# A change to a kernel

A Trainium2 kernel in raw Bass. Each change is traced through the code before it is run; then its result is given, and at the end why.

## The inputs

From the reference program:

~~~python
kernel_name = 'mk_vit_tower_postln_d1_tok_img768_r4_ef3a3f'
~~~

The reference program's inputs, by name, type and shape:

~~~text
x: float32 [32, 3, 64, 64]
L0_tok_W: float32 [192, 768]
L0_tok_b: float32 [192]
L0_attn_in_proj_w: float32 [4, 768, 192]
L0_attn_conv_w: float32 [4, 384, 4]
L0_attn_conv_b: float32 [4, 384]
L0_attn_x_proj_w: float32 [4, 44, 384]
L0_attn_dt_proj_w: float32 [4, 384, 12]
L0_attn_dt_proj_b: float32 [4, 384]
L0_attn_A_log: float32 [4, 384, 16]
L0_attn_D_param: float32 [4, 384]
L0_attn_out_proj_w: float32 [4, 192, 384]
L0_attn_ln_g: float32 [4, 192]
L0_attn_ln_b: float32 [4, 192]
L0_ffn_Wr: float32 [8, 192]
L0_ffn_Wi: float32 [8, 768, 192]
L0_ffn_bi: float32 [8, 768]
L0_ffn_Wo: float32 [8, 192, 768]
L0_ffn_bo: float32 [8, 192]
~~~

## The kernel

This version passes the check below. Parts that the changes do not touch are left out, as marked.

~~~python
import concourse.bass as bass
from concourse import mybir
from contextlib import ExitStack
LAYERS = 4
D = 192
DI = 384
NST = 16
RANK = 12
KCONV = 4
T = 16
B = 32
G = 2
GB = B // G
GT = GB * T
NTOK = B * T
C = DI // 128
DK = D // 2
PATCH = 768
PC = PATCH // 128
EPS = 1e-5
A_LOG_MAX = 80.0
PAIRS = NST // 2
# ... lines 23 to 33 stand in the diff
TC = NTOK // 128
SM_CONVW, SM_CONVB, SM_DTB, SM_DP = 0, 4, 5, 6
SM = 7
def tower_program(nc, patches, tok_w, tok_b, in_w, xp_w, dt_w, out_w, lngb, smalls, a_log,
                  wr, wi, bi, wo, bo, eye, sel, iota8, out):
    fp32 = mybir.dt.float32
    bf16 = mybir.dt.bfloat16
    u32 = mybir.dt.uint32
# ... lines 42 to 48 stand in the diff
        def sb(name, shape, dt=fp32):
            return ctx.enter_context(nc.sbuf_tensor(name, shape, dt))
        def sbs(name, shape, dt=fp32):
            return stack_ctx.enter_context(nc.sbuf_tensor(name, shape, dt))
        def pb(name, shape, dt=fp32):
            return ctx.enter_context(nc.psum_tensor(name, shape, dt))
        def sem(name):
            return ctx.enter_context(nc.semaphore(name))
        ident = sb("ident", [128, 128])
# ... lines 58 to 64 stand in the diff
        bi_sb = sb("bi_sb", [128, E, FC])
        wi_sb = sb("wi_sb", [DK, 2, 2, F])
        wo_sb = sb("wo_sb", [128, 2, FC, D])
# ... lines 68 to 70 left out
        tokw_sb = sbs("tokw_sb", [128, PC, D])
        tokb_sb = sbs("tokb_sb", [128, D])
        sm_sb = sbs("sm_sb", [128, LAYERS, C, SM])
        alog_sb = sbs("alog_sb", [128, LAYERS, C, NST])
# ... lines 75 to 93 stand in the diff
        absx = sbs("absx", [128, C, GT])
        zexp = sbs("zexp", [128, C, GT])
# ... lines 96 to 103 stand in the diff
        dA = sbs("dA", [128, RA, 2 * GT])
        hs = sbs("hs", [128, RH, 2 * GT])
        hC = sbs("hC", [128, RC, 2 * GT])
        Cb = sbs("Cb", [128, RCB, 2 * GT])
        ys = sbs("ys", [128, C, GT])
        yg = sbs("yg", [128, C, GT])
        bst = sbs("bst", [128, 2, 6])
        mv = sbs("mv", [128, 2, 2])
# ... lines 112 to 118 stand in the diff
        psC = pb("psC", [128, 512])
        psS = pb("psS", [128, 512])
        def Y(c):
            return psY[:, c // 2, (c % 2) * GT:(c % 2 + 1) * GT]
        def half(i):
            return psS[:, i * GT:(i + 1) * GT]
        def bt(ap):
            return ap.rearrange("p (b t) -> p b t", t=T)
        ld_const, ld_tok, ld_sm = sem("ld_const"), [sem("ld_tok0"), sem("ld_tok1")], sem("ld_sm")
        ld_pre, ld_post = sem("ld_pre"), sem("ld_post")
        zeros_set, dA_zero, mhalf_set, acap_done = sem("zeros_set"), sem("dA_zero"), sem("mhalf_set"), sem("acap_done")
        sel_done = sem("sel_done")
        ea_done, na_done = sem("ea_done"), sem("na_done")
        tok_mm, tok_done, h0_done = sem("tok_mm"), sem("tok_done"), sem("h0_done")
        xT_mm, xT_done = sem("xT_mm"), sem("xT_done")
        in_mm = sem("in_mm")
        conv0, conv1, conv2, conv3 = sem("conv0"), sem("conv1"), sem("conv2"), sem("conv3")
        z_done, xc_done = sem("z_done"), sem("xc_done")
        xp_mm, dtlow_done, bch = sem("xp_mm"), sem("dtlow_done"), sem("bch")
# ... lines 138 to 145 stand in the diff
                                                       sem("hC_done"), sem("y_mm"))
        y_zero = sem("y_zero")
        ys_done, yg_done, out_mm, bst_done, mv_done = (sem("ys_done"), sem("yg_done"), sem("out_mm"),
                                                       sem("bst_done"), sem("mv_done"))
        vpe_done, rstd_done, resb_done, nrm_done, nrmg_done, x_done = (
            sem("vpe_done"), sem("rstd_done"), sem("resb_done"), sem("nrm_done"), sem("nrmg_done"), sem("x_done"))
        out_done = sem("out_done")
        ld_ffn, ld_wi, ld_wo = sem("ld_ffn"), [sem("ld_wi0"), sem("ld_wi1")], [sem("ld_wo0"), sem("ld_wo1")]
        hsum_done, fst_done, fmv_done = sem("hsum_done"), sem("fst_done"), sem("fmv_done")
        fvpe_done, frstd_done, hh_done = sem("fvpe_done"), sem("frstd_done"), sem("hh_done")
        hT_mm, hT_done, logit_mm = sem("hT_mm"), sem("hT_done"), sem("logit_mm")
        top_done, topi_done, gap_done, egap_done = (sem("top_done"), sem("topi_done"), sem("gap_done"),
                                                    sem("egap_done"))
        topf_done, den_done, w1_done, w2_done = sem("topf_done"), sem("den_done"), sem("w1_done"), sem("w2_done")
        gw_done, gate_done, gateT_mm, gateT_done = (sem("gw_done"), sem("gate_done"), sem("gateT_mm"),
# ... lines 161 to 167 stand in the diff
        with nc.Block() as block:
            @block.sync
            def _(sp):
                sp.dma_start(tokw_sb[:, :, :], tok_w).then_inc(ld_tok[0], 16)
                for j in range(PC):
                    sp.dma_start(pat_sb[:, j, 0:GT], patches[:, j, 0:GT]).then_inc(ld_tok[0], 16)
                sp.dma_start(tokb_sb[:, :], tok_b).then_inc(ld_const, 16)
                sp.dma_start(ident[:, :], eye).then_inc(ld_const, 16)
                sp.dma_start(selc[:, :], sel).then_inc(ld_const, 16)
                sp.dma_start(sm_sb[:, :, :, :], smalls).then_inc(ld_sm, 16)
                sp.dma_start(alog_sb[:, :, :, :], a_log).then_inc(ld_sm, 16)
                sp.dma_start(lngb_sb[:, :, :, :], lngb).then_inc(ld_sm, 16)
                def load_pre(l):
                    if l:
                        sp.wait_ge(dt_mm, 2 * 2 * l)
# ... lines 183 to 190 left out
                for j in range(PC):
                    sp.dma_start(pat_sb[:, j, GT:], patches[:, j, GT:]).then_inc(ld_tok[1], 16)
# ... lines 193 to 204 left out
            def _(pe):
                def tok(g):
# ... lines 207 to 209 left out
                    for j in range(2):
                        lo = g * GT + j * 128
                        for k in range(PC):
# ... lines 213 to 227 stand in the diff
                            mm = pe.matmul(half(h), inw_sb[:, k, (e + h) * 128:(e + h + 1) * 128], xT[:, g, k, :],
                                           start=(k == 0), stop=(k == 1))
                    mm.then_inc(in_mm, 1)
                def pre_a(s, g, l):
                    pe.wait_ge(ld_pre, LDPRE * (l + 1))
                    pe.wait_ge(xT_done, s + 1)
                    in_proj(g, 0)
                def pre_b(s, g):
                    pe.wait_ge(raw_done, C * s + 1)
                    in_proj(g, 2)
                def pre_c(s, g):
                    pe.wait_ge(raw_done, C * s + 2)
                    in_proj(g, 4)
                def x_proj(s, g):
                    pe.wait_ge(xc_done, s + 1)
                    pe.wait_ge(raw_done, C * (s + 1))
                    for c in range(C):
                        mm = pe.matmul(half(0), xpw_sb[:, c, :], xc[:, g, c, :], start=(c == 0), stop=(c == C - 1))
# ... lines 246 to 252 stand in the diff
                def dt_proj_b(s):
                    pe.wait_ge(xdt_done, C * s + 2)
                    pe.matmul(half(0), dtw_sb[:, 256:384], dtlow[:, :], start=True, stop=True).then_inc(dt_mm, 1)
                def out_proj(s, l):
                    pe.wait_ge(yg_done, s + 1)
                    pe.wait_ge(ld_post, LDPOST * (l + 1))
                    pe.wait_ge(xdt_done, C * min(s + 2, RUNS))
                    for j in range(2):
                        for c in range(C):
                            mm = pe.matmul(psS[:, j * D:(j + 1) * D], yg[:, c, j * 128:(j + 1) * 128], outw_sb[:, c, :],
                                           start=(c == 0), stop=(c == C - 1))
                    mm.then_inc(out_mm, 1)
                def broadcast(s, g, p):
# ... lines 266 to 268 left out
                    if p == 0:
                        pe.wait_ge(bcl, s + 1)
                    if n >= 2:
                        pe.wait_ge(mul_done, C * (n - 1))
                    for i in range(2):
                        mm = pe.matmul(psB[:, n % 2, i * GT:(i + 1) * GT], sel_sb[:, 2 * p + i, :], BC[:, g, :],
                                       start=True, stop=True)
                    mm.then_inc(B_mm, 1)
                    if n >= 1:
                        pe.wait_ge(Cb_done, n)
                    for i in range(2):
                        mm = pe.matmul(psC[:, i * GT:(i + 1) * GT], sel_sb[:, NST + 2 * p + i, :], BC[:, g, :],
                                       start=True, stop=True)
                    mm.then_inc(C_mm, 1)
# ... lines 283 to 288 left out
                def y_sum(s, k):
                    n = UNITS * s + k
                    pe.wait_ge(hC_done, n + 1)
                    for i in range(2):
                        mm = pe.matmul(Y(k % C), ident[:, :], hC[:, n % RC, i * GT:(i + 1) * GT],
                                       start=False, stop=(k >= UNITS - C and i == 1), skip_group_check=True)
                    mm.then_inc(y_mm, 1)
# ... lines 296 to 302 stand in the diff
                x_proj(0, 0)
# ... lines 304 to 310 stand in the diff
                        if k < UNITS:
                            if k == 0:
# ... lines 313 to 317 left out
                        if k >= LAG:
                            y_sum(s, k - LAG)
# ... lines 320 to 327 stand in the diff
                                pre_a(q, 1 - g, q // 2)
                            if k == AT_PE['pre_b']:
                                pre_b(q, 1 - g)
                            if k == AT_PE['pre_c']:
                                pre_c(q, 1 - g)
                            if k == AT_PE['x_proj']:
                                x_proj(q, 1 - g)
                            if k == AT_PE['dt_proj_a']:
                                dt_proj_a(q)
# ... lines 337 to 348 stand in the diff
                        act.wait_ge(conv3, C * s)
                        act.wait_ge(z_done, s)
                    act.activation(raw[:, 2 * i:2 * i + 2, :], psS[:, :].rearrange("p (i n) -> p i n", i=2),
                                   ACT.Copy).then_inc(raw_done, 1)
                def conv_last_tap(s, l, c):
# ... lines 354 to 356 left out
                    act.activation(acc[:, c, :], raw[:, c, :], ACT.Identity,
                                   scale=sm_sb[:, l, c, SM_CONVW + 3:SM_CONVW + 4],
                                   bias=sm_sb[:, l, c, SM_CONVB:SM_CONVB + 1]).then_inc(conv0, 1)
                def silus(s, g):
                    act.wait_ge(conv3, C * (s + 1))
# ... lines 362 to 389 stand in the diff
                    n = UNITS * s + k
                    if k == 0:
                        act.wait_ge(dt_done, s + 1)
                    if n >= RA:
                        act.wait_ge(scan_done, n - RA + 1)
                    for i in range(2):
                        st = 2 * p + i
                        a = act.activation(bt(dA[:, n % RA, i * GT:(i + 1) * GT])[:, :, 1:T],
                                           bt(dt[:, g, c, :])[:, :, 1:T], ACT.Exp,
                                           scale=na_sb[:, l, c, st:st + 1])
                    a.then_inc(dA_done, 1)
                def C_copy(s, p):
                    n = PAIRS * s + p
                    act.wait_ge(C_mm, n + 1)
                    if n >= RCB:
                        act.wait_ge(hC_done, C * (n - RCB + 1))
                    act.activation(Cb[:, n % RCB, :], psC[:, :], ACT.Copy).then_inc(Cb_done, 1)
                act.wait_ge(ld_const, 48)
                act.activation(sel_sb[:, :, :], selc[:, :].rearrange("p (n o) -> p n o", o=1)
                               .to_broadcast([128, 2 * NST, 128]), ACT.Copy).then_inc(sel_done, 1)
                act.wait_ge(ld_sm, 48)
                act.wait_ge(acap_done, 1)
# ... lines 412 to 418 stand in the diff
                for c in range(C):
# ... lines 420 to 430 stand in the diff
                    l, g = s // 2, s % 2
                    q = s + 1
                    for k in range(UNITS):
                        if k == 0:
                            C_copy(s, 0)
# ... lines 436 to 445 stand in the diff
                                conv_last_tap(q, ql, 1)
                            if k == AT_ACT['raw_b']:
                                raw_copy(q, 1)
                                conv_last_tap(q, ql, 2)
                            if k == AT_ACT['raw_c']:
                                raw_copy(q, 2)
                            if k == AT_ACT['silus']:
                                silus(q, qg)
                            if k == AT_ACT['x_proj_out']:
                                x_proj_out(q, qg)
                            if k == AT_ACT['dt_bias_a']:
                                dt_bias(q, ql, 0)
                                dt_bias(q, ql, 1)
                            if k == AT_ACT['dt_bias_b']:
                                dt_bias(q, ql, 2)
                            if k == AT_ACT['exp']:
# ... lines 462 to 475 stand in the diff
                        for c in cs:
                            dve.wait_ge([conv0, conv1, conv2][k - 1], C * s + c + 1)
                            av = bt(acc[:, c, :])[:, :, k:T]
# ... lines 479 to 513 stand in the diff
                    p, c = k // C, k % C
                    n = UNITS * s + k
# ... lines 516 to 521 left out
                    dve.tensor_tensor(psD[:, n % 2, :].rearrange("p (i n) -> p i n", i=2),
                                      u[:, g, c:c + 1, :].to_broadcast([128, 2, GT]),
                                      psB[:, (PAIRS * s + p) % 2, :].rearrange("p (i n) -> p i n", i=2),
                                      ALU.mult).then_inc(mul_done, 1)
                def scan(s, k):
# ... lines 527 to 529 left out
                    if n >= RH:
                        dve.wait_ge(hC_done, n - RH + 1)
                    dve.tensor_tensor_scan(hs[:, n % RH, :], dA[:, n % RA, :], psD[:, n % 2, :], 0.0,
                                           ALU.mult, ALU.add).then_inc(scan_done, 1)
                def gate_a(s, l, g):
                    dve.wait_ge(y_mm, UNITS * (s + 1))
                    for c in range(C):
                        dve.scalar_tensor_tensor(ys[:, c, :], xc[:, g, c, :], sm_sb[:, l, c, SM_DP:SM_DP + 1], Y(c),
                                                 ALU.mult, ALU.add).then_inc(ys_done, 1)
                def gate_b(s, g):
# ... lines 540 to 542 left out
                    dve.tensor_tensor(yg[:, :, :], ys[:, :, :], sz[:, g, :, :], ALU.mult).then_inc(yg_done, 1)
                def norm_stats(s):
                    dve.wait_ge(out_mm, s + 1)
                    for j in range(2):
                        dve.bn_stats(bst[:, j, :], psS[:, j * D:(j + 1) * D]).then_inc(bst_done, 1)
# ... lines 548 to 564 stand in the diff
                dve.wait_ge(ld_sm, 48)
                dve.tensor_scalar(acap_sb[:, :, :, :], alog_sb[:, :, :, :], A_LOG_MAX, None,
                                  ALU.min).then_inc(acap_done, 1)
# ... lines 568 to 578 stand in the diff
                    q = s + 1
                    ql, qg = q // 2, q % 2
                    mul(s, g, 0)
                    for k in range(UNITS):
# ... lines 583 to 585 left out
                        if s > 0:
                            pl = (s - 1) // 2
                            if k == AT_DVE['gate']:
                                gate_a(s - 1, pl, 1 - g)
                                gate_b(s - 1, 1 - g)
# ... lines 591 to 631 stand in the diff
                        pool.wait_ge(lpa, s)
                    pool.tensor_tensor(rest[:, :, :], zexp[:, :, :], wm1[:, :, :], ALU.subtract).then_inc(rest_done, 1)
                def times_C(s, k):
# ... lines 635 to 639 left out
                    if n >= RC:
                        pool.wait_ge(y_mm, n - RC + 1)
                    pool.tensor_tensor(hC[:, n % RC, :], hs[:, n % RH, :], Cb[:, (PAIRS * s + p) % RCB, :],
# ... lines 643 to 648 stand in the diff
                    for k in range(UNITS):
                        times_C(s, k)
# ... lines 651 to 660 stand in the diff
        fmv = sb("fmv", [128, TC, 2])
        fvpe = sb("fvpe", [128, TC])
        frstd = sb("frstd", [128, TC])
        hh = sb("hh", [128, TC, D])
        hT = sb("hT", [DK, 2, NTOK])
        hT_hi, hT_lo = sb("hT_hi", [DK, 2, NTOK], fp32r), sb("hT_lo", [DK, 2, NTOK], fp32r)
        wi_hi, wi_lo = sb("wi_hi", [DK, 2, 2, F], fp32r), sb("wi_lo", [DK, 2, 2, F], fp32r)
        wo_hi, wo_lo = sb("wo_hi", [128, 2, FC, D], fp32r), sb("wo_lo", [128, 2, FC, D], fp32r)
        top = sb("top", [128, TC, 8])
        topi = sb("topi", [128, TC, 8], u32)
        topf = sb("topf", [128, TC, 8])
# ... lines 672 to 677 left out
        gate = sb("gate", [128, TC, E])
        gateT = sb("gateT", [E, NTOK])
        RG = 4
# ... lines 681 to 685 left out
        RU = len(up)
# ... lines 687 to 692 left out
        with nc.Block() as block:
            @block.sync
            def _(sp):
# ... lines 696 to 700 left out
                sp.wait_ge(fin_done, TC)
                sp.dma_start(out.rearrange("(j p) d -> p j d", p=128), fout[:, :, :]).then_inc(out_done, 16)
# ... lines 703 to 708 stand in the diff
                        mm = pe.transpose(psB[0:DK, k, j * 128:(j + 1) * 128], hh[:, j, k * DK:(k + 1) * DK],
                                          ident[:, :])
                    mm.then_inc(hT_mm, 1)
                pe.wait_ge(hT_done, 2)
                pe.wait_ge(ld_ffn, 64)
                for j in range(TC):
                    for k in range(2):
                        mm = pe.matmul(psC[:, j * E:(j + 1) * E], hT[:, k, j * 128:(j + 1) * 128], wr_sb[:, k, :],
                                       start=(k == 0), stop=(k == 1))
                mm.then_inc(logit_mm, 1)
                def up_proj(m):
# ... lines 720 to 727 left out
                    for k in range(2):
                        for a, b in PARTS:
                            mm = pe.matmul(up[m % RU], (wi_hi, wi_lo)[a][:, e % 2, k, f * 128:(f + 1) * 128],
                                           (hT_hi, hT_lo)[b][:, k, :], start=(i == 0), stop=(i == 5))
                            i += 1
                    mm.then_inc(up_mm, 1)
                def down_proj(m):
# ... lines 735 to 743 left out
                    for j in range(TC):
                        for i, (a, b) in enumerate(PARTS):
                            mm = pe.matmul(down(e, j), (hg_hi, hg_lo)[a][:, m % RG, j * 128:(j + 1) * 128],
# ... lines 747 to 753 left out
                for j in range(TC):
                    mm = pe.transpose(psS[0:E, j * 128:(j + 1) * 128], gate[:, j, :], ident[:, :])
                mm.then_inc(gateT_mm, 1)
                pe.wait_ge(gateT_done, 1)
                for j in range(TC):
                    mm = pe.matmul(down(1, j), gateT[:, j * 128:(j + 1) * 128], bo_sb[:, :], start=True, stop=True)
# ... lines 760 to 766 left out
            def _(act):
# ... lines 768 to 772 left out
                def gelu(m):
# ... lines 774 to 777 left out
                    act.activation(hg[:, m % RG, :], up[m % RU], ACT.Gelu, bias=bi_sb[:, e, f:f + 1]).then_inc(gelu_done, 1)
                def hidden_hi(m):
# ... lines 780 to 782 left out
                    act.activation(hg_hi[:, m % RG, :], hg[:, m % RG, :], ACT.Copy).then_inc(hghi_done, 1)
# ... lines 784 to 787 left out
                act.activation(gateT[:, :], psS[0:E, :], ACT.Copy).then_inc(gateT_done, 1)
# ... lines 789 to 793 left out
            def _(dve):
                def split_weights(e):
                    sl = e % 2
                    for n, (w, hi, lo, ld, done) in enumerate(((wi_sb, wi_hi, wi_lo, ld_wi, wi_split),
# ... lines 798 to 801 left out
                        dve.tensor_copy(hi[:, sl, :, :], w[:, sl, :, :]).then_inc(done, 1)
                        dve.wait_ge(done, 2 * e + 1)
                        dve.tensor_tensor(lo[:, sl, :, :], w[:, sl, :, :], hi[:, sl, :, :].bitcast(fp32),
                                          ALU.subtract).then_inc(done, 1)
                def norm(i, src, dst, sums_done, done):
                    dve.wait_ge(sums_done[0], sums_done[1])
                    for j in range(TC):
                        dve.bn_stats(fst[:, j, :], src[:, j, :]).then_inc(fst_done, 1)
                    for j in range(TC):
                        dve.wait_ge(fst_done, TC * i + j + 1)
                        dve.bn_aggr(fmv[:, j, :], fst[:, j, :]).then_inc(fmv_done, 1)
                    dve.wait_ge(frstd_done, i + 1)
# ... lines 814 to 823 stand in the diff
                dve.wait_ge(hT_split, 1)
                dve.tensor_tensor(hT_lo[:, :, :], hT[:, :, :], hT_hi[:, :, :].bitcast(fp32),
                                  ALU.subtract).then_inc(hT_split, 1)
                dve.wait_ge(logit_mm, 1)
                for j in range(TC):
                    dve.max(top[:, j, :], psC[:, j * E:(j + 1) * E]).then_inc(top_done, 1)
                for j in range(TC):
                    dve.wait_ge(top_done, j + 1)
                    dve.max_index(topi[:, j, :], top[:, j, :], psC[:, j * E:(j + 1) * E]).then_inc(topi_done, 1)
                dve.tensor_tensor(gap[:, :], top[:, :, 1], top[:, :, 0], ALU.subtract).then_inc(gap_done, 1)
# ... lines 834 to 836 left out
                dve.tensor_scalar(den[:, :], egap[:, :], 1.0, None, ALU.add).then_inc(den_done, 1)
# ... lines 838 to 840 left out
                dve.tensor_tensor(wtop[:, 1, :], egap[:, :], wtop[:, 0, :], ALU.mult).then_inc(w2_done, 1)
# ... lines 842 to 844 left out
                for i, dst in enumerate((gw, gw2)):
                    for j in range(TC):
                        dve.tensor_scalar(dst[:, j, :], iota_sb[:, :], topf[:, j, i:i + 1], wtop[:, i, j:j + 1],
                                          ALU.is_equal, ALU.mult).then_inc(gw_done, 1)
                dve.wait_ge(gw_done, 2 * TC)
                dve.tensor_tensor(gate[:, :, :], gw[:, :, :], gw2[:, :, :], ALU.add).then_inc(gate_done, 1)
                dve.wait_ge(bo_mm, 1)
                dve.wait_ge(hh_done, TC)
                for j in range(TC):
                    dve.tensor_tensor(facc[:, j, :], down(1, j), hh[:, j, :], ALU.add).then_inc(facc_done, 1)
# ... lines 855 to 867 left out
            def _(pool):
# ... lines 869 to 874 left out
                for m in range(M):
# ... lines 876 to 878 left out
                    pool.tensor_tensor(hg_lo[:, m % RG, :], hg[:, m % RG, :], hg_hi[:, m % RG, :].bitcast(fp32),
                                       ALU.subtract).then_inc(hg_split, 1)
# ... lines 881 to 883 left out
def kernel(**inputs):
# ... lines 885 to 891 left out
    def on_all(m):
        return _np.repeat(m[None], 128, 0)
    i = {n: _np.asarray(v) for n, v in inputs.items()}
    at = {n[len("L0_attn_"):]: v for n, v in i.items() if n.startswith("L0_attn_")}
# ... lines 896 to 899 left out
    pt = i["x"].reshape(B, 3, side, p, side, p).transpose(0, 2, 4, 3, 5, 1).reshape(NTOK, PATCH)
    a["patches"] = rows(pt.T, PC)
    a["tok_w"] = rows(i["L0_tok_W"].T, PC)
    a["tok_b"] = on_all(i["L0_tok_b"])
    a["in_w"] = rows(at["in_proj_w"].transpose(0, 2, 1), 2)
    xp = at["x_proj_w"]
    bc = xp[:, RANK:]
    pad = _np.zeros((LAYERS, 2 * NST - RANK, DI), xp.dtype)
# ... lines 908 to 914 stand in the diff
    a["a_log"] = at["A_log"].reshape(LAYERS, C, 128, NST).transpose(2, 0, 1, 3)
    a["wr"] = rows(ff["Wr"].T, 2)
    a["wi"] = rows(ff["Wi"].transpose(0, 2, 1), 2)
    a["bi"] = ff["bi"].reshape(E, FC, 128).transpose(2, 0, 1)
    a["wo"] = rows(ff["Wo"].transpose(0, 2, 1), FC)
    a["bo"] = ff["bo"]
    a["iota8"] = on_all(_np.arange(E, dtype=_np.float32))
    a["eye"] = _np.eye(128, dtype=_np.float32)
    a["sel"] = _np.concatenate([_np.zeros((32, 32), _np.float32)] + 3 * [_np.eye(32, dtype=_np.float32)], 0)
# ... lines 924 to 933 left out
~~~

## The check

Each version is built for the chip and then run in the instruction-level simulator with its race detector on. The run must end, and the outputs must be finite and agree with the reference within bounds. A version can fail by a data race, a semaphore race, a deadlock, NaN or inf, wrong values, a read of memory that it has not written, or a refusal by the build. The simulator fills memory that was never written with NaN and refuses most reads of bytes that still belong to an earlier tile.

## Change 1, to the kernel above

~~~diff
--- before.py
+++ after.py
@@ -23,11 +23,11 @@
 UNITS = PAIRS * C
 RUNS = LAYERS * G
 LAG = 3
-AT_PE = dict(out_proj=3, transposes=6, pre_a=8, pre_b=9, pre_c=10, x_proj=12, dt_proj_a=14, dt_proj_b=15)
-AT_ACT = dict(xT_copy=9, raw_a=11, raw_b=12, raw_c=13, silus=14, x_proj_out=15, dt_bias_a=17, dt_bias_b=18,
-              exp=19, ln=20)
-AT_DVE = dict(gate=2, stats=4, norm=5, conv_a=8, conv_b=9, split_a=12, split_b=13, round=17, floor=18, end=20)
-AT_POOL = dict(res_bias=0, rstd=4, rest=17)
+AT_PE = dict(out_proj=2, transposes=6, pre_a=8, pre_b=9, pre_c=10, x_proj=12, dt_proj_a=15, dt_proj_b=16)
+AT_ACT = dict(normalize=6, raw_a=10, raw_b=11, raw_c=12, silus=14, x_proj_out=15, split_mid=17, split_low=19,
+              dt_bias_a=17, dt_bias_b=18, exp=19, ln=20)
+AT_DVE = dict(gate=1, stats=4, norm=7, conv_a=10, conv_b=10, round=18, end=21)
+AT_POOL = dict(res_bias=0, rstd=3, split_a=13, split_b=15, rest=18)
 E = 8
 F = 768
 FC = F // 128
@@ -42,7 +42,7 @@
     fp32r = mybir.dt.float32r
     ALU = mybir.AluOpType
     ACT = mybir.ActivationFunctionType
-    RA, RH, RC, RCB = 6, 4, 4, 3
+    RA, RH, RC, RCB = 8, 6, 6, 4
     ctx = ExitStack()
     with ctx:
         stack_ctx = ExitStack()
@@ -58,7 +58,7 @@
         zeros = sb("zeros", [128, 512], bf16)
         mhalf = sb("mhalf", [128, TC])
         h0 = sb("h0", [128, G, 2, D])
-        xres = sb("xres", [128, G, 2, D])
+        xT = sb("xT", [DK, G, 2, GT])
         iota_sb = sb("iota_sb", [128, E])
         wr_sb = sb("wr_sb", [DK, 2, E])
         bo_sb = sb("bo_sb", [E, D])
@@ -75,19 +75,19 @@
         acap_sb = sbs("acap_sb", [128, LAYERS, C, NST])
         ea_sb = sbs("ea_sb", [128, LAYERS, C, NST])
         na_sb = sbs("na_sb", [128, LAYERS, C, NST])
-        lngb_sb = sbs("lngb_sb", [128, LAYERS, 2, D])
+        lngb_sb = sbs("lngb_sb", [DK, LAYERS, 2, 2])
         inw_sb = sbs("inw_sb", [DK, 2, 2 * DI])
         xpw_sb = sbs("xpw_sb", [128, C, 128])
         dtw_sb = sbs("dtw_sb", [RANK, DI])
         outw_sb = sbs("outw_sb", [128, C, D])
-        resb = sbs("resb", [128, G, 2, D])
-        xT = sbs("xT", [DK, G, 2, GT])
+        xTb = sbs("xTb", [DK, G, 2, GT])
         raw = sbs("raw", [128, 2 * C, GT])
         acc = sbs("acc", [128, C, GT])
         xc = sbs("xc", [128, G, C, GT])
         sz = sbs("sz", [128, G, C, GT])
         dtlow = sbs("dtlow", [RANK, GT])
         BC = sbs("BC", [128, G, GT], bf16)
+        BCf = sbs("BCf", [128, GT])
         rem = sbs("rem", [128, GT])
         rem2 = sbs("rem2", [128, GT])
         xdt = sbs("xdt", [128, C, GT])
@@ -96,8 +96,7 @@
         lnw = sbs("lnw", [128, C, GT])
         wm1 = sbs("wm1", [128, C, GT])
         lp = sbs("lp", [128, C, GT])
-        relx = sbs("relx", [128, C, GT])
-        floor = sbs("floor", [128, C, GT])
+        lq = sbs("lq", [128, C, GT])
         rest = sbs("rest", [128, C, GT])
         dt = sbs("dt", [128, G, C, GT])
         u = sbs("u", [128, G, C, GT])
@@ -112,7 +111,8 @@
         vpe = sbs("vpe", [128, 2])
         rstd = sbs("rstd", [128, 2])
         nrm = sbs("nrm", [128, 2, D])
-        nrmg = sbs("nrmg", [128, 2, D])
+        nmean = sbs("nmean", [128, 2])
+        nmr = sbs("nmr", [128, 2])
         psY = pb("psY", [128, 2, 512])
         psB = pb("psB", [128, 2, 512])
         psD = pb("psD", [128, 2, 512])
@@ -138,8 +138,8 @@
         rem_done, bcm, rem2_done, bcl = sem("rem_done"), sem("bcm"), sem("rem2_done"), sem("bcl")
         dt_mm, abs_done, xdt_done, raw_done = sem("dt_mm"), sem("abs_done"), sem("xdt_done"), sem("raw_done")
         zexp_done, lnw_done, wm1_done = sem("zexp_done"), sem("lnw_done"), sem("wm1_done")
-        lpa, lpb, relx_done, floor_done, rest_done = (sem("lpa"), sem("lpb"), sem("relx_done"), sem("floor_done"),
-                                                      sem("rest_done"))
+        lpa, lpb, rest_done, bcf_done, xTb_done = sem("lpa"), sem("lpb"), sem("rest_done"), sem("bcf_done"), sem("xTb_done")
+        nmean_done, nmr_done, nT_mm = sem("nmean_done"), sem("nmr_done"), sem("nT_mm")
         dt_done, u_done = sem("dt_done"), sem("u_done")
         B_mm, C_mm, Cb_done = sem("B_mm"), sem("C_mm"), sem("Cb_done")
         dA_done, mul_done, scan_done, hC_done, y_mm = (sem("dA_done"), sem("mul_done"), sem("scan_done"),
@@ -161,7 +161,7 @@
                                                     sem("gateT_done"))
         bo_mm, facc_done = sem("bo_mm"), sem("facc_done")
         up_mm, gelu_done, down_mm = sem("up_mm"), sem("gelu_done"), sem("down_mm")
-        fin_done = sem("fin_done")
+        fin_done, x_mm = sem("fin_done"), sem("x_mm")
         wi_split, wo_split, hT_split, hghi_done, hg_split = (sem("wi_split"), sem("wo_split"), sem("hT_split"),
                                                              sem("hghi_done"), sem("hg_split"))
         LDPRE, LDPOST = 3 * 16, 1 * 16
@@ -213,15 +213,20 @@
                             mm = pe.matmul(psS[:, j * D:(j + 1) * D], pat_sb[:, k, lo:lo + 128], tokw_sb[:, k, :],
                                            start=(k == 0), stop=(k == PC - 1))
                     mm.then_inc(tok_mm, 1)
-                def transposes(q, g):
-                    pe.wait_ge(x_done, q + 1)
-                    if q < 2:
-                        pe.wait_ge(h0_done, q + 1)
+                def tok_transposes(g):
+                    pe.wait_ge(h0_done, g + 1)
                     for k in range(2):
                         for j in range(2):
                             mm = pe.transpose(psS[0:DK, k * GT + j * 128:k * GT + (j + 1) * 128],
-                                              xres[:, g, j, k * DK:(k + 1) * DK], ident[:, :])
+                                              h0[:, g, j, k * DK:(k + 1) * DK], ident[:, :])
                     mm.then_inc(xT_mm, 1)
+                def norm_transposes(s):
+                    pe.wait_ge(nrm_done, 2 * (s + 1))
+                    for k in range(2):
+                        for j in range(2):
+                            mm = pe.transpose(psS[0:DK, k * GT + j * 128:k * GT + (j + 1) * 128],
+                                              nrm[:, j, k * DK:(k + 1) * DK], ident[:, :])
+                    mm.then_inc(nT_mm, 1)
                 def in_proj(g, e):
                     for h in range(2):
                         for k in range(2):
@@ -246,7 +251,7 @@
                     mm.then_inc(xp_mm, 1)
                 def dt_proj_a(s):
                     pe.wait_ge(dtlow_done, s + 1)
-                    pe.wait_ge(rem_done, s + 1)
+                    pe.wait_ge(bcf_done, s + 1)
                     for c in range(2):
                         mm = pe.matmul(half(c), dtw_sb[:, c * 128:(c + 1) * 128], dtlow[:, :], start=True, stop=True)
                     mm.then_inc(dt_mm, 1)
@@ -296,7 +301,7 @@
                 pe.wait_ge(ld_const, 48)
                 pe.wait_ge(zeros_set, 1)
                 tok(0)
-                transposes(0, 0)
+                tok_transposes(0)
                 pre_a(0, 0, 0)
                 pre_b(0, 0)
                 pre_c(0, 0)
@@ -304,7 +309,7 @@
                 dt_proj_a(0)
                 dt_proj_b(0)
                 tok(1)
-                transposes(1, 1)
+                tok_transposes(1)
                 for s in range(RUNS):
                     l, g = s // 2, s % 2
                     for k in range(UNITS + LAG):
@@ -320,8 +325,8 @@
                         if s > 0:
                             if k == AT_PE['out_proj']:
                                 out_proj(s - 1, (s - 1) // 2)
-                            if k == AT_PE['transposes'] and s + 1 < RUNS:
-                                transposes(s + 1, 1 - g)
+                            if k == AT_PE['transposes']:
+                                norm_transposes(s - 1)
                         if s + 1 < RUNS:
                             q = s + 1
                             if k == AT_PE['pre_a']:
@@ -337,12 +342,21 @@
                             if k == AT_PE['dt_proj_b']:
                                 dt_proj_b(q)
                 out_proj(RUNS - 1, LAYERS - 1)
+                norm_transposes(RUNS - 1)
             @block.scalar
             def _(act):
-                def xT_copy(q, g):
-                    act.wait_ge(xT_mm, q + 1)
+                def xT_copy(g):
+                    act.wait_ge(xT_mm, g + 1)
                     act.activation(xT[:, g, :, :], psS[0:DK, :].rearrange("p (k n) -> p k n", k=2),
                                    ACT.Copy).then_inc(xT_done, 1)
+                def normalize(s):
+                    act.wait_ge(rstd_done, s + 1)
+                    act.wait_ge(nmr_done, s + 1)
+                    if s:
+                        act.wait_ge(nT_mm, s)
+                    for j in range(2):
+                        act.activation(nrm[:, j, :], psS[:, j * D:(j + 1) * D], ACT.Identity,
+                                       scale=rstd[:, j:j + 1], bias=nmr[:, j:j + 1]).then_inc(nrm_done, 1)
                 def raw_copy(s, i):
                     act.wait_ge(in_mm, C * s + i + 1)
                     if s and i == 0:
@@ -362,28 +376,41 @@
                     act.activation(xc[:, g, :, :], acc[:, :, :], ACT.Silu).then_inc(xc_done, 1)
                     act.wait_ge(raw_done, C * (s + 1))
                     act.activation(sz[:, g, :, :], raw[:, C:2 * C, :], ACT.Silu).then_inc(z_done, 1)
+                    exp_ln_tables()
                 def x_proj_out(s, g):
                     act.wait_ge(xp_mm, s + 1)
+                    if s:
+                        act.wait_ge(dt_mm, 2 * s)
+                        act.wait_ge(rem_done, s)
                     act.activation(dtlow[:, :], psS[0:RANK, 0:GT], ACT.Copy).then_inc(dtlow_done, 1)
-                    act.activation(BC[:, g, :], half(0), ACT.Copy).then_inc(bch, 1)
+                    act.activation(BCf[:, :], half(0), ACT.Copy).then_inc(bcf_done, 1)
+                    act.wait_ge(bcf_done, s + 1)
+                    act.activation(BC[:, g, :], BCf[:, :], ACT.Copy).then_inc(bch, 1)
+                def split_mid(s, g):
+                    act.wait_ge(rem_done, s + 1)
+                    act.activation(BC[64:128, g, :], rem[64:128, :], ACT.Copy).then_inc(bcm, 1)
+                def split_low(s, g):
+                    act.wait_ge(rem2_done, s + 1)
+                    act.activation(BC[96:128, g, :], rem2[96:128, :], ACT.Copy).then_inc(bcl, 1)
                 def dt_bias(s, l, c):
                     act.wait_ge(dt_mm, 2 * s + c // 2 + 1)
                     if c == 0 and s > 0:
-                        act.wait_ge(relx_done, s)
+                        act.wait_ge(dt_done, s)
                     act.activation(xdt[:, c, :], half(c % 2), ACT.Identity,
                                    bias=sm_sb[:, l, c, SM_DTB:SM_DTB + 1]).then_inc(xdt_done, 1)
+                def exp_ln_tables():
+                    act.preload_act_table_set("natural_log_exp_and_others")
                 def softplus_exp(s):
                     act.wait_ge(xdt_done, C * (s + 1))
                     if s:
-                        act.wait_ge(floor_done, s)
-                        act.wait_ge(rest_done, s)
+                        act.wait_ge(lpb, s)
                     act.activation(absx[:, :, :], xdt[:, :, :], ACT.Abs).then_inc(abs_done, 1)
                     act.wait_ge(abs_done, s + 1)
                     act.activation(zexp[:, :, :], absx[:, :, :], ACT.Exp, scale=-1.0).then_inc(zexp_done, 1)
                 def softplus_ln(s):
                     act.wait_ge(zexp_done, s + 1)
                     if s:
-                        act.wait_ge(lpb, s)
+                        act.wait_ge(lpa, s)
                     act.activation(lnw[:, :, :], zexp[:, :, :], ACT.Ln, bias=1.0).then_inc(lnw_done, 1)
                 def decay(s, l, g, k):
                     p, c = k // C, k % C
@@ -412,7 +439,7 @@
                 act.activation(ea_sb[:, :, :, :], acap_sb[:, :, :, :], ACT.Exp).then_inc(ea_done, 1)
                 act.wait_ge(ea_done, 1)
                 act.activation(na_sb[:, :, :, :], ea_sb[:, :, :, :], ACT.Copy, scale=-1.0).then_inc(na_done, 1)
-                xT_copy(0, 0)
+                xT_copy(0)
                 raw_copy(0, 0)
                 raw_copy(0, 1)
                 raw_copy(0, 2)
@@ -420,11 +447,13 @@
                     conv_last_tap(0, 0, c)
                 silus(0, 0)
                 x_proj_out(0, 0)
+                split_mid(0, 0)
+                split_low(0, 0)
                 for c in range(C):
                     dt_bias(0, 0, c)
                 softplus_exp(0)
                 softplus_ln(0)
-                xT_copy(1, 1)
+                xT_copy(1)
                 act.wait_ge(na_done, 1)
                 act.wait_ge(dA_zero, 1)
                 for s in range(RUNS):
@@ -436,10 +465,14 @@
                         decay(s, l, g, k)
                         if k % C == 1 and k // C + 1 < PAIRS:
                             C_copy(s, k // C + 1)
+                        if s > 0 and k == AT_ACT['normalize']:
+                            normalize(s - 1)
                         if q < RUNS:
                             ql, qg = q // 2, q % 2
-                            if s > 0 and k == AT_ACT['xT_copy']:
-                                xT_copy(q, qg)
+                            if k == AT_ACT['split_mid']:
+                                split_mid(q, qg)
+                            if k == AT_ACT['split_low']:
+                                split_low(q, qg)
                             if k == AT_ACT['raw_a']:
                                 raw_copy(q, 0)
                                 conv_last_tap(q, ql, 0)
@@ -462,14 +495,14 @@
                                 softplus_exp(q)
                             if k == AT_ACT['ln']:
                                 softplus_ln(q)
+                normalize(RUNS - 1)
             @block.vector
             def _(dve):
                 def tok_out(g):
                     dve.wait_ge(tok_mm, g + 1)
-                    for dst, done in ((xres, x_done), (h0, h0_done)):
-                        for j in range(2):
-                            t = dve.tensor_tensor(dst[:, g, j, :], psS[:, j * D:(j + 1) * D], tokb_sb[:, :], ALU.add)
-                        t.then_inc(done, 1)
+                    for j in range(2):
+                        t = dve.tensor_tensor(h0[:, g, j, :], psS[:, j * D:(j + 1) * D], tokb_sb[:, :], ALU.add)
+                    t.then_inc(h0_done, 1)
                 def conv_taps(s, l, cs):
                     sems = [conv1, conv2, conv3]
                     for k in range(1, KCONV):
@@ -479,35 +512,19 @@
                             dve.scalar_tensor_tensor(av, bt(raw[:, c, :])[:, :, 0:T - k],
                                                      sm_sb[:, l, c, SM_CONVW + 3 - k:SM_CONVW + 4 - k], av,
                                                      ALU.mult, ALU.add).then_inc(sems[k - 1], 1)
-                def split_bc(s, g):
-                    dve.wait_ge(bch, s + 1)
-                    dve.tensor_tensor(rem[:, :], half(0), BC[:, g, :], ALU.subtract).then_inc(rem_done, 1)
-                def split_bc2(s, g):
-                    dve.wait_ge(rem_done, s + 1)
-                    dve.tensor_copy(BC[64:128, g, :], rem[64:128, :]).then_inc(bcm, 1)
-                    dve.wait_ge(bcm, s + 1)
-                    dve.tensor_tensor(rem2[96:128, :], rem[96:128, :], BC[96:128, g, :], ALU.subtract).then_inc(rem2_done, 1)
-                    dve.wait_ge(rem2_done, s + 1)
-                    dve.tensor_copy(BC[96:128, g, :], rem2[96:128, :]).then_inc(bcl, 1)
                 def softplus_round(s):
                     dve.wait_ge(zexp_done, s + 1)
                     dve.tensor_scalar(wm1[:, :, :], zexp[:, :, :], 1.0, 1.0, ALU.add, ALU.subtract).then_inc(wm1_done, 1)
-                def softplus_floor(s):
-                    if s:
-                        dve.wait_ge(dt_done, s)
-                    dve.tensor_scalar(relx[:, :, :], xdt[:, :, :], 0.0, None, ALU.max).then_inc(relx_done, 1)
-                    dve.wait_ge(relx_done, s + 1)
-                    dve.scalar_tensor_tensor(floor[:, :, :], zexp[:, :, :], 0.5, relx[:, :, :], ALU.mult,
-                                             ALU.add).then_inc(floor_done, 1)
-                    dve.wait_ge(rest_done, s + 1)
-                    dve.tensor_tensor(lp[:, :, :], rest[:, :, :], relx[:, :, :], ALU.add).then_inc(lpa, 1)
                 def softplus_end(s, g):
                     dve.wait_ge(lnw_done, s + 1)
+                    dve.wait_ge(rest_done, s + 1)
+                    dve.tensor_tensor(lp[:, :, :], rest[:, :, :], lnw[:, :, :], ALU.add).then_inc(lpa, 1)
                     dve.wait_ge(lpa, s + 1)
-                    dve.tensor_tensor(lp[:, :, :], lp[:, :, :], lnw[:, :, :], ALU.add).then_inc(lpb, 1)
+                    dve.scalar_tensor_tensor(lq[:, :, :], zexp[:, :, :], 0.5, lp[:, :, :], ALU.mult,
+                                             ALU.max).then_inc(lpb, 1)
                     dve.wait_ge(lpb, s + 1)
-                    dve.wait_ge(floor_done, s + 1)
-                    dve.tensor_tensor(dt[:, g, :, :], lp[:, :, :], floor[:, :, :], ALU.max).then_inc(dt_done, 1)
+                    dve.scalar_tensor_tensor(dt[:, g, :, :], xdt[:, :, :], 0.0, lq[:, :, :], ALU.max,
+                                             ALU.add).then_inc(dt_done, 1)
                     dve.wait_ge(dt_done, s + 1)
                     dve.tensor_tensor(u[:, g, :, :], dt[:, g, :, :], xc[:, g, :, :], ALU.mult).then_inc(u_done, 1)
                 def mul(s, g, k):
@@ -548,17 +565,13 @@
                     for j in range(2):
                         dve.wait_ge(bst_done, 2 * s + 1 + j)
                         dve.bn_aggr(mv[:, j, :], bst[:, j, :]).then_inc(mv_done, 1)
-                def norm_apply(s, l, g):
-                    dve.wait_ge(rstd_done, s + 1)
-                    for j in range(2):
-                        dve.tensor_scalar(nrm[:, j, :], psS[:, j * D:(j + 1) * D], mv[:, j, 0:1], rstd[:, j:j + 1],
-                                          ALU.subtract, ALU.mult).then_inc(nrm_done, 1)
-                    dve.wait_ge(nrm_done, 2 * (s + 1))
-                    dve.tensor_tensor(nrmg[:, :, :], nrm[:, :, :],
-                                      lngb_sb[:, l, 0:1, :].to_broadcast([128, 2, D]), ALU.mult).then_inc(nrmg_done, 1)
-                    dve.wait_ge(nrmg_done, s + 1)
-                    dve.wait_ge(resb_done, s + 1)
-                    dve.tensor_tensor(xres[:, g, :, :], nrmg[:, :, :], resb[:, g, :, :], ALU.add).then_inc(x_done, 1)
+                def residual(s, l, g):
+                    dve.wait_ge(nT_mm, s + 1)
+                    dve.wait_ge(xTb_done, s + 1)
+                    for k in range(2):
+                        x = dve.scalar_tensor_tensor(xT[:, g, k, :], psS[0:DK, k * GT:(k + 1) * GT],
+                                                     lngb_sb[:, l, k, 0:1], xTb[:, g, k, :], ALU.mult, ALU.add)
+                    x.then_inc(xT_done, 1)
                 dve.memset(zeros[:, :], 0.0).then_inc(zeros_set, 1)
                 dve.memset(dA[:, :, :], 0.0).then_inc(dA_zero, 1)
                 dve.wait_ge(ld_const, 48)
@@ -568,11 +581,8 @@
                 tok_out(0)
                 conv_taps(0, 0, (0, 1))
                 conv_taps(0, 0, (2,))
-                split_bc(0, 0)
-                split_bc2(0, 0)
                 tok_out(1)
                 softplus_round(0)
-                softplus_floor(0)
                 softplus_end(0, 0)
                 for s in range(RUNS):
                     l, g = s // 2, s % 2
@@ -591,41 +601,51 @@
                             if k == AT_DVE['stats']:
                                 norm_stats(s - 1)
                             if k == AT_DVE['norm']:
-                                norm_apply(s - 1, pl, 1 - g)
+                                residual(s - 1, pl, 1 - g)
                         if q < RUNS:
                             if k == AT_DVE['conv_a']:
                                 conv_taps(q, ql, (0, 1))
                             if k == AT_DVE['conv_b']:
                                 conv_taps(q, ql, (2,))
-                            if k == AT_DVE['split_a']:
-                                split_bc(q, qg)
-                            if k == AT_DVE['split_b']:
-                                split_bc2(q, qg)
                             if k == AT_DVE['round']:
                                 softplus_round(q)
-                            if k == AT_DVE['floor']:
-                                softplus_floor(q)
                             if k == AT_DVE['end']:
                                 softplus_end(q, qg)
                 s = RUNS - 1
                 gate_a(s, LAYERS - 1, 1)
                 gate_b(s, 1)
                 norm_stats(s)
-                norm_apply(s, LAYERS - 1, 1)
+                residual(s, LAYERS - 1, 1)
             @block.gpsimd
             def _(pool):
                 pool.memset(mhalf[:, :], -0.5).then_inc(mhalf_set, 1)
                 def res_bias(s, l, g):
-                    pool.wait_ge(x_done, s + 1)
-                    pool.tensor_tensor(resb[:, g, :, :], xres[:, g, :, :],
-                                       lngb_sb[:, l, 1:2, :].to_broadcast([128, 2, D]), ALU.add).then_inc(resb_done, 1)
-                def rstd_pow(s):
+                    pool.wait_ge(xT_done, s + 1)
+                    pool.wait_ge(ld_sm, 48)
+                    pool.tensor_tensor(xTb[:, g, :, :], xT[:, g, :, :],
+                                       lngb_sb[:, l, :, 1:2].to_broadcast([DK, 2, GT]), ALU.add).then_inc(xTb_done, 1)
+                def norm_scale(s):
                     pool.wait_ge(mv_done, 2 * (s + 1))
                     if s:
-                        pool.wait_ge(rstd_done, s)
+                        pool.wait_ge(nrm_done, 2 * s)
                     pool.tensor_scalar(vpe[:, :], mv[:, :, 1], EPS, None, ALU.add).then_inc(vpe_done, 1)
+                    pool.tensor_scalar(nmean[:, :], mv[:, :, 0], -1.0, None, ALU.mult).then_inc(nmean_done, 1)
                     pool.wait_ge(vpe_done, s + 1)
                     pool.tensor_tensor(rstd[:, :], vpe[:, :], mhalf[:, 0:2], ALU.pow).then_inc(rstd_done, 1)
+                    pool.wait_ge(rstd_done, s + 1)
+                    pool.wait_ge(nmean_done, s + 1)
+                    pool.tensor_tensor(nmr[:, :], nmean[:, :], rstd[:, :], ALU.mult).then_inc(nmr_done, 1)
+                def split_rest(s, g):
+                    pool.wait_ge(bch, s + 1)
+                    if s:
+                        pool.wait_ge(bcm, s)
+                        pool.wait_ge(rem2_done, s)
+                    pool.tensor_tensor(rem[:, :], BCf[:, :], BC[:, g, :], ALU.subtract).then_inc(rem_done, 1)
+                def split_rest2(s, g):
+                    pool.wait_ge(bcm, s + 1)
+                    if s:
+                        pool.wait_ge(bcl, s)
+                    pool.tensor_tensor(rem2[:, :], rem[:, :], BC[:, g, :], ALU.subtract).then_inc(rem2_done, 1)
                 def log1p_rest(s):
                     pool.wait_ge(wm1_done, s + 1)
                     if s:
@@ -643,6 +663,8 @@
                                        ALU.mult).then_inc(hC_done, 1)
                 pool.wait_ge(mhalf_set, 1)
                 pool.wait_ge(ld_sm, 48)
+                split_rest(0, 0)
+                split_rest2(0, 0)
                 log1p_rest(0)
                 for s in range(RUNS):
                     l, g = s // 2, s % 2
@@ -651,10 +673,14 @@
                         if k == AT_POOL['res_bias']:
                             res_bias(s, l, g)
                         if s > 0 and k == AT_POOL['rstd']:
-                            rstd_pow(s - 1)
+                            norm_scale(s - 1)
+                        if s + 1 < RUNS and k == AT_POOL['split_a']:
+                            split_rest(s + 1, 1 - g)
+                        if s + 1 < RUNS and k == AT_POOL['split_b']:
+                            split_rest2(s + 1, 1 - g)
                         if s + 1 < RUNS and k == AT_POOL['rest']:
                             log1p_rest(s + 1)
-                rstd_pow(RUNS - 1)
+                norm_scale(RUNS - 1)
         stack_ctx.close()
         hsum = sb("hsum", [128, TC, D])
         fst = sb("fst", [128, TC, 6])
@@ -703,6 +729,13 @@
                 sp.wait_ge(out_done, 16)
             @block.tensor
             def _(pe):
+                pe.wait_ge(xT_done, RUNS + 2)
+                for g, bank in enumerate((psS, psC)):
+                    for j in range(2):
+                        for k in range(2):
+                            mm = pe.transpose(bank[:, j * D + k * DK:j * D + (k + 1) * DK],
+                                              xT[:, g, k, j * 128:(j + 1) * 128], ident[0:DK, 0:DK])
+                    mm.then_inc(x_mm, 1)
                 pe.wait_ge(hh_done, TC)
                 for k in range(2):
                     for j in range(TC):
@@ -814,10 +847,11 @@
                     for j in range(TC):
                         dve.tensor_scalar(dst[:, j, :], src[:, j, :], fmv[:, j, 0:1], frstd[:, j:j + 1],
                                           ALU.subtract, ALU.mult).then_inc(done, 1)
-                dve.wait_ge(x_done, RUNS + 2)
-                dve.tensor_tensor(hsum[:, :, :], h0[:, :, :, :].rearrange("p g j d -> p (g j) d"),
-                                  xres[:, :, :, :].rearrange("p g j d -> p (g j) d"), ALU.add).then_inc(hsum_done, 1)
-                norm(0, hsum, hh, (hsum_done, 1), hh_done)
+                for g, bank in enumerate((psS, psC)):
+                    dve.wait_ge(x_mm, g + 1)
+                    dve.tensor_tensor(hsum[:, 2 * g:2 * g + 2, :], bank[:, 0:2 * D].rearrange("p (j d) -> p j d", j=2),
+                                      h0[:, g, :, :], ALU.add).then_inc(hsum_done, 1)
+                norm(0, hsum, hh, (hsum_done, 2), hh_done)
                 split_weights(0)
                 dve.wait_ge(hT_done, 2)
                 dve.tensor_copy(hT_hi[:, :, :], hT[:, :, :]).then_inc(hT_split, 1)
@@ -908,7 +942,7 @@
     a["xp_w"] = rows(_np.concatenate([xp[:, :RANK], pad, bc, bc, bc], 1).transpose(0, 2, 1), C)
     a["dt_w"] = at["dt_proj_w"].transpose(0, 2, 1)
     a["out_w"] = rows(at["out_proj_w"].transpose(0, 2, 1), C)
-    a["lngb"] = on_all(_np.stack([at["ln_g"], at["ln_b"]], 1))
+    a["lngb"] = _np.stack([at["ln_g"], at["ln_b"]], -1).reshape(LAYERS, 2, DK, 2).transpose(2, 0, 1, 3)
     small = _np.concatenate([at["conv_w"], at["conv_b"][..., None], at["dt_proj_b"][..., None],
                              at["D_param"][..., None]], -1)
     a["smalls"] = small.reshape(LAYERS, C, 128, SM).transpose(2, 0, 1, 3)
~~~

### Trace

1. Hunks in order.
- Schedule tables AT_* move; rings RA, RH, RC, RCB grow to 8, 6, 6, 4.
- `xres` is dropped, `xT` becomes persistent; `lngb_sb` is [96, 4, 2, 2]; new `xTb`, `BCf`, `lq`, `nmean`, `nmr`; new semaphores `bcf_done`, `xTb_done`, `nmean_done`, `nmr_done`, `nT_mm`, `x_mm`.
- PE: `tok_transposes` (h0 to psS), `norm_transposes` (nrm to psS, `nT_mm`); `dt_proj_a` waits on `bcf_done`.
- ACT: `normalize` (psS to nrm), `x_proj_out` through `BCf`, `split_mid`, `split_low`, a table preload, altered waits in `dt_bias`, `softplus_exp`, `softplus_ln`.
- DVE: `tok_out` writes h0 only; split and floor removed; new `softplus_end`; `residual` writes xT.
- POOL: `res_bias`, `norm_scale`, `split_rest`, `split_rest2`.
- FFN block: xT transposed back into psS and psC; `hsum` in two parts. Host `lngb` relaid.

2. Counts of `xT_done`. xT_copy(0) gives 1, xT_copy(1) gives 2, residual(s) gives s+3. pre_a(q) waits q+1: q=2 needs 3, residual(0), group 0. q=7 needs 8, residual(5), group 1. res_bias(s) waits s+1, the same producer and group. The final value is 2+8=10=RUNS+2. Could ACT and DVE increments swap? residual(0) needs `nT_mm`≥1, from normalize(0), which needs out_proj(0), whose wait `xdt_done`≥6 lies after pre_a(1) waited `xT_done`≥2. The order is fixed.

3. psS in the prologue. tok_transposes(g) waits `h0_done`≥g+1, now the only DVE read of psS in tok_out. The waits of tok(g) are left out (lines 207 to 209). xT_copy(1) reads psS; the next PE writer pre_a(1) waits `xT_done`≥2. dt_proj_a(s) waits `dtlow_done` and `bcf_done`, the two ACT reads of psS; the removed DVE read no longer exists.

4. psS in run s, for out_proj(s-1). DVE bn_stats reads, bn_aggr waits `bst_done`, POOL waits `mv_done`≥2s, ACT normalize waits `rstd_done` and `nmr_done`. So ACT reads the bank after DVE finished. norm_transposes waits `nrm_done`≥2(s+1) for its own s, both normalize writes. residual waits `nT_mm`; pre_a(s+1) waits `xT_done`≥s+2, that residual. out_proj(7) after the loop: was residual(6) finished with psS? out_proj(7) waits `yg_done`≥8; gate_b(7) comes later on DVE than residual(6), with many scans between whose increments are waited on. Each residual instruction reads psS columns covering 0..511 and one increment on k=1 marks both.

5. Is there a cycle in run s≥1? Positions by engine, cross waits only:
- DVE k=1 gate_a waits `y_mm`≥24s, issued by PE at the tail of run s-1. PE k=2 out_proj needs it and needs `xdt_done`≥3(s+1), from ACT k=17, 18 of run s-1.
- DVE k=4 stats needs PE k=2. POOL k=3 norm_scale waits `mv_done` from DVE k=4. DVE up to k=4 needs scan(n) waiting `hC_done`≥n-5, far behind. PE at k=0 broadcasts pair 1 needing `Cb_done`, at ACT k=0; pair 1 is first used by unit 3, which mul reaches at about DVE k=2. PE k=3 y_sum(0) needs times_C(0). All available.
- POOL is blocked at k=3 having done times_C 0..3. ACT k=6 normalize needs POOL k=3; decay(6) waits `scan_done`≥n-7, and C_copy(2) at k=4 needs PE's broadcast of pair 2. That broadcast sits at PE k=6 or earlier, before norm_transposes in the same trip, and waits `mul_done`≥3(n-1), units 0..2, and `Cb_done` for pair 1 from ACT k=1. y_sum(3) at k=6 needs times_C(3), done. No cycle.
- DVE k=7 residual needs PE k=6 transposes, needing ACT k=6. PE k=8 pre_a needs DVE k=7; DVE units up to 8 need pair 2 only.
- ACT k=10 raw_a needs PE k=8; C_copy(4) at ACT k=10 needs the broadcast of pair 4. If that broadcast is at PE k=12, PE k=9 pre_b waits `raw_done` from raw_copy(q,0), which stands after C_copy(s,4) at ACT k=10: a cycle. Test with C_copy(3) at ACT k=7 and the old raw_a=11: in the passing code C_copy(4) at k=10 preceded raw_a at 11 and pre_b was at PE k=9, so pair 4 is broadcast at PE k≤9. The lead is at least three units; the lines fixing it (313 to 317) are left out. Redo with that lead: pair 3 at k≤6, before norm_transposes, waits `mul_done` for units 0..5 and `Cb_done` for pair 2 (ACT k=4). DVE reaches mul(5) at k=4 or 5; scan(5) waits `hC_done`≥n-5, unit -1. Free. Pair 4 at PE k≤9 needs mul of units up to 8; mul(8) is at DVE k=7, and residual at k=7 needs only PE k=6. If pair 4 came before k=6's transposes it would need `Cb_done` of pair 3 (ACT k=7), after normalize at k=6, and mul(8); pair 3 cannot be earlier than the psB ring allows, and the old code had pre_a at k=8 behind DVE k=5. A lead of three fits.
- DVE k=10 conv_taps (0,1) needs conv0 from ACT raw_a k=10 (c=0 and 1), then (2,) needs ACT k=11 raw_b, needing PE k=9 pre_b. ACT k=11 decay waits scan n-7. C_copy(4) done. ACT k=12 raw_c needs PE k=10. PE k=12: pair 5 needs mul up to unit 11, issued at DVE k=10 before conv. x_proj needs silus at ACT k=14, behind C_copy(5) at k=13 needing pair 5, issued earlier in PE k=12. y_sum(9) needs scan 9. Free.
- POOL k=13 split_rest needs `bch` from ACT k=15; ACT k=13 C_copy waits `hC_done` for n-3 pairs, far back; decay(15) needs scan 7. PE stays at k=12 until ACT 14. Free. POOL k=15 needs ACT k=17 split_mid; C_copy(6) at ACT k=16 needs PE k=15 pair 6, mul 14, y_sum(12) done. ACT k=17 dt_bias needs PE k=15. POOL k=18 needs DVE k=18 round, needing ACT k=19 exp; before it C_copy(7) at k=19 needs PE k=18 pair 7, mul 17, y_sum(15) at most, times_C 18 done. split_low needs POOL k=15. DVE scan(18) needs hC 12. Free.

6. Splits. BCf rewrite waits `rem_done`≥s. rem rewrite waits `bcm`, `rem2_done`. rem2 rewrite waits `bcl`. split_low writes BC[96:128] after `rem2_done`. Rows 96..127 hold mid when rem2 is formed, so low is right. BC[g] rewrite for q against PE reads of run q-2: x_proj_out waits `xp_mm`, later on PE.

7. Softplus buffers. xdt rewrite waits `dt_done`≥s. zexp rewrite waits `lpb`≥s, covering lq, and through `lpa` the rest, wm1 and lnw readers. lnw rewrite waits `lpa`. rest rewrite waits `lpa`. lp and lq rewrites by run q: `lnw_done` follows dt_bias, which waited `dt_done`≥q. dt = relu(x) + max(z/2, rest+lnw) equals the old max(rest+relu+lnw, z/2+relu).

8. Norm buffers. nrm rewrite waits `nT_mm`≥s; rstd, nmr, nmean, vpe wait `nrm_done`≥2s. mv rewrite by bn_aggr(s): its chain runs from gate and out_proj, after residual(s-1). xTb[g] rewrite by res_bias(s) waits residual(s-2), its reader. xT rewrite waits `xTb_done`; PE in_proj reads precede via `nT_mm`. Layout: lngb[p,l,k,·] is feature k·96+p, matching xT. rstd·x − mean·rstd is correct.

9. FFN. Transposes [96,128] with `ident[0:96,0:96]` give tokens × 96 columns; psS then psC, different banks from DVE's read. logit matmuls into psC and gateT into psS follow `hh_done`, after `hsum_done`≥2.

10. Space. Per partition the rings add (2+2+2+1)·2 KiB=14 KiB, BCf 1 KiB, xTb 4 KiB; resb 3, lngb about 6, floor 3, nrmg 1.5 KiB go; xT replaces xres in the persistent part. Net about +3 KiB; the total cannot be formed. Of `preload_act_table_set` the Trainium skill does not say; the set name is real.

11. No cycle and no unordered access was found in the printed lines. The riskiest new access is ACT normalize reading psS after DVE stats, closed by `act.wait_ge(rstd_done, s + 1)`. Residual risk lies in the unseen broadcast lead and the preload call. The forecast is a pass.

Verdict before the run: it passes the check (chance of passing: 66 in 100).

### Result

The version passed the check.

## Why change 1 passed

A near version failed with a data race:

~~~text
RaceCondition: Serialization hazard (Pool instruction with Q7 core 6 reading SBUF partitions 96-111 then Pool instruction with Q7 core 0 reading SBUF partitions 96-111): the earlier instruction is Pool instruction #27 and engine Pool is only synchronized with Pool instructions through #25 when the current instruction issues; two Q7 cores both reading, or both writing, the same 16 SBUF partitions at the same time can corrupt data and hang the Pool engine (seen on trn2 hardware). Make the Pool engine wait for the earlier instruction's completion before it issues the current one.
Earlier instruction:
[cut]
~~~

From that version to this one:

~~~diff
--- before.py
+++ after.py
@@ -646,6 +646,5 @@
                     if s:
                         pool.wait_ge(bcl, s)
-                    pool.tensor_tensor(rem2[96:128, :], rem[96:128, :], BC[96:128, g, :],
-                                       ALU.subtract).then_inc(rem2_done, 1)
+                    pool.tensor_tensor(rem2[:, :], rem[:, :], BC[:, g, :], ALU.subtract).then_inc(rem2_done, 1)
                 def log1p_rest(s):
                     pool.wait_ge(wm1_done, s + 1)
~~~

The closest call was on POOL, in the new `split_rest2`. It follows `times_C` at k = `AT_POOL['split_b']` = 15 with waits only on `bcm` and `bcl`; through `split_mid`'s wait on `rem_done`, `bcm` covers POOL only up to `split_rest` at k=13, so no completion of that `times_C` stands between the two.

The near version kept the slices of the removed DVE line, `rem2[96:128, :], rem[96:128, :], BC[96:128, g, :]`. Q7 cores count from the operand's start partition, so start 96 gives partitions 96-111 to core 0, while a start-0 instruction gives them to core 6 (6·16 = 96). That is the message's pair: core 6, then core 0, both reading 96-111, with POOL synchronized only through #25 when #27 was the earlier instruction. The earlier one is likely `times_C`; its name is cut. On DVE those slices involved no Q7 core.

The rule comes from the message: two cores may not both read, or both write, the same 16 partitions unsynchronized, whatever the tensors. The Trainium skill, GPSIMD Engine Reference, adds that consecutive Pool instructions do not order the cores.

The passing line, `pool.tensor_tensor(rem2[:, :], rem[:, :], BC[:, g, :], ALU.subtract)`, starts at partition 0, like every printed POOL operand, so core 6 keeps 96-111. Rows 0-95 of `rem2` go unused, since `split_low` reads `rem2[96:128, :]`. Chip behaviour: not run.

The trace in hindsight. Steps 4, 5 and 7 carried the forecast. The Q7 hazard was never tested: step 6 checked `split_rest2` for waits and values, not start partition, and step 11 named `normalize` as riskiest.

Step 4 is false at "Each residual instruction reads psS columns covering 0..511": k=0 reads columns 0..255 and k=1 reads 256..511, so only the two together cover the bank. Step 10 is false at "resb 3, lngb about 6, floor 3" as a full list: `relx` (3 KiB) also goes, `lq` adds 3, and `xT` moving out frees 4 while costing 1 more than `xres`; net about +2.5 KiB.

Steps 3 and 5 rested on left-out lines, the broadcast lead being inferred. The pass settles that lead, space and the preload call for build and simulator.

To carry over. When an instruction on a partition slice moves from DVE to POOL, check its start partition: a start other than 0 shifts the Q7 core map, so where it and an earlier POOL instruction with another start partition both read, or both write, the same 16 partitions, it needs a wait or an explicit drain that covers the earlier one's completion, or operands that start at the earlier one's partition.
